# Moving the last-trip normalise and ReLU of the vector-summed slices from the scalar engine to the vector engine

A Trainium2 kernel in raw Bass, reviewed for correctness before it was run.

## The reference

~~~python
import numpy as np
import jax
import jax.numpy as jnp
def _softmax(x, axis=-1):
    return jax.nn.softmax(x, axis=axis)
def _gelu(x):
    return jax.nn.gelu(x, approximate=True)
def _silu(x):
    return jax.nn.silu(x)
def _sigmoid(x):
    return jax.nn.sigmoid(x)
def _layernorm(x, axis=-1, eps=1e-05):
    m = jnp.mean(x, axis=axis, keepdims=True)
    v = jnp.var(x, axis=axis, keepdims=True)
    return (x - m) / jnp.sqrt(v + eps)
def _scatter_add(tgt, idx, src, axis=0):
    return tgt.at[idx].add(src)
def _segment_sum(src, seg, n):
    return jax.ops.segment_sum(src, seg, n)
kernel_name = 'mk_adj_preln_d1_adj_r2_5f6166'
def setup_inputs(seed: int=0):
    np.random.seed(seed)
    _w = jnp.asarray
    def _rec_inputs():
        import jax
        import jax.numpy as jnp
        _gk = jax.random.key(seed)
        x = 7.22e-05 + 1 * jax.random.normal(jax.random.fold_in(_gk, 1), (64, 128, 1024), jnp.float32)
        _a = jax.random.bernoulli(jax.random.fold_in(_gk, 2), 0.03125, (128, 128))
        _a = jnp.logical_or(_a, jnp.swapaxes(_a, -1, -2))
        _a = jnp.logical_or(_a, jnp.eye(128, dtype=bool))
        _af = _a.astype(jnp.float32)
        _af = _af * jax.random.uniform(jax.random.fold_in(_gk, 3), (128, 128), jnp.float32, 0.05, 0.27663)
        adj = _af
        return (x, adj)
    x, adj = _rec_inputs()
    def _L0_gnn_setup():
        import jax, jax.numpy as jnp
        import numpy as np
        N, B, T = (1024, 16, 128)
        key = jax.random.key(seed)
        k1, k2, k3, k4 = jax.random.split(key, 4)
        x = jax.random.normal(k1, (B, T, N), dtype=jnp.float32)
        weight = jax.random.normal(k2, (T, T), dtype=jnp.float32) * (1.0 / np.sqrt(T))
        bias = jax.random.normal(k3, (T,), dtype=jnp.float32) * 0.01
        u = jax.random.uniform(k4, (N * N, 2), dtype=jnp.float32, minval=1e-06, maxval=1.0 - 1e-06)
        gumbel = -jnp.log(-jnp.log(u))
        return {'x': x, 'weight': weight, 'bias': bias, 'gumbel': gumbel}
    _L0_gnn_all = _L0_gnn_setup()
    _L0_gnn_in = {k: v for k, v in _L0_gnn_all.items() if k in ('bias', 'gumbel')}
    del _L0_gnn_all
    return {'x': x, 'adj': adj, 'L0_gnn_bias': _L0_gnn_in['bias'], 'L0_gnn_gumbel': _L0_gnn_in['gumbel']}
def reference(x, adj, L0_gnn_bias, L0_gnn_gumbel):
    import jax
    import jax.numpy as jnp
    def _L0_gnn_ref(x, weight, bias, gumbel):
        import jax, jax.numpy as jnp
        import numpy as np
        N, B, T = (1024, 16, 128)
        xp = jnp.transpose(x, (2, 0, 1))
        n = xp.shape[0]
        xs = jax.lax.stop_gradient(xp)
        x_avg = xs.mean(axis=1)
        x_norm = x_avg / jnp.maximum(jnp.linalg.norm(x_avg, axis=-1, keepdims=True), 1e-12)
        sim = (x_norm @ x_norm.T + 1.0) * 0.5
        sim_flat = sim.reshape(-1)
        score0 = sim_flat + gumbel[:, 0]
        score1 = 1.0 - sim_flat + gumbel[:, 1]
        adj = (score0 > score1).astype(xp.dtype).reshape(n, n)
        adj_sym = jnp.clip(adj + adj.T, 0.0, 1.0)
        nmask = jnp.clip(adj_sym + jnp.eye(n, dtype=xp.dtype), 0.0, 1.0)
        common = nmask @ nmask.T
        max_common = common.max()
        valid = adj_sym * (common > 1.0).astype(xp.dtype) > 0
        struct = jnp.where(valid, common / max_common * common, 0.0)
        W = adj * struct
        deg = W.sum(axis=0)
        dinv = jnp.where(deg > 0, deg ** (-0.5), 0.0)
        Wn = dinv[:, None] * W * dinv[None, :]
        xw = jnp.einsum('nbt,to->nbo', xp, weight)
        out = jnp.einsum('sd,sbt->dbt', Wn, xw) + bias
        return jnp.transpose(out, (1, 2, 0))
    h = jnp.maximum(_layernorm(x, axis=-1), 0.0)
    x = x + _L0_gnn_ref(h, adj, L0_gnn_bias, L0_gnn_gumbel)
    return x
_drawn_inputs = setup_inputs
def setup_inputs(seed=0):
    import zlib
    import numpy as np
    out = dict(_drawn_inputs(seed))
    spreads = {}
    factors = {'L0_gnn_bias': 6.683, 'L0_gnn_gumbel': 5.902}
    for name, (base, spread) in spreads.items():
        noise = np.random.default_rng([zlib.crc32(name.encode()), seed]).standard_normal(out[name].shape)
        drawn = base * np.exp(spread * noise) if base else spread * noise
        out[name] = jnp.asarray(drawn.astype(out[name].dtype))
    for name, factor in factors.items():
        out[name] = (out[name] * factor).astype(out[name].dtype)
    return out
~~~

## The kernel before

This version passed the check below.

Parts that the change does not touch are left out, as marked.

~~~python
from contextlib import ExitStack
import concourse.bass as bass
from concourse import mybir
ALU = mybir.AluOpType
ACT = mybir.ActivationFunctionType
AX_X = mybir.AxisListType.X
F32 = mybir.dt.float32
F16 = mybir.dt.float16
BF16 = mybir.dt.bfloat16
P = 128
BODY1 = 16
KEPT = (0, 8)
KEEP_AFTER = (4, 15)
POOL_SUMS = (0, 3, 6, 8, 12)
VECTOR_SUMS = (10, 12, 14)
NORM_GROUPS = ((0, 2), (2, 2), (4, 4), (8, 4), (12, 2), (14, 2))
BODY = 8
RESIDENT = 0
GUMBEL_SLOTS = 7
GUMBEL_AFTER = (1, 5, 9, 13)
SUMMED = 3
EPS = 1e-5
NORM_MIN = 1e-12
TINY = 1e-30
COMMON_SCALE = 0.125
W_SCALE = 1024.0
Y_SCALE = 256.0
def gnn_kernel(nc, x, adj, bias, gumbel, out):
    B, T, N = x.shape
    C = N // P
    H = 512
    TRIPS1, TRIPS = B // BODY1, B // BODY
    NG, HS = len(NORM_GROUPS), 8
    PAIRS = BODY // 2
    HC = C // 2
    NP, NT, NK = len(POOL_SUMS), BODY1 - len(POOL_SUMS), len(KEPT)
    TENSOR_SUMS = tuple(j for j in range(BODY1) if j not in POOL_SUMS)
    assert SUMMED == C - 5
    assert T == P and N == 2 * H and B % BODY == B % BODY1 == 0 and NK * TRIPS1 == TRIPS and PAIRS % 2 == 0 and RESIDENT == 0
    gumbel_rows = gumbel.rearrange("(c p d) g -> c p (d g)", p=P, d=N)
    bias_col = bias.rearrange("(t o) -> t o", o=1)
    with ExitStack() as ctx:
        def sb(name, shape, dt=F32):
            return ctx.enter_context(nc.sbuf_tensor(name, shape, dt))
        def sem(name):
            return ctx.enter_context(nc.semaphore(name))
# ... lines 47 to 65 left out
        stats = sb("stats", [P, 4, 12])
        moments = sb("moments", [P, BODY1, 2])
        var_eps = sb("var_eps", [P, 4])
        neg_mean = sb("neg_mean", [P, 4])
        eps = sb("eps", [P, 4])
        minus_one = sb("minus_one", [P, 4])
        neg_half = sb("neg_half", [P, C])
        rstd = sb("rstd", [P, B])
        nbias = sb("nbias", [P, B])
        norm2 = sb("norm2", [P, C])
        rnorm = sb("rnorm", [P, C])
# ... lines 77 to 89 left out
        S, sq, xn = (hring[:, k, :] for k in (0, 1, 3))
        x1 = ([xring[:, k, :] for k in range(8)] + [ybuf[:, k, :] for k in range(7)] + [obuf[:, 0, :]])
        gum7 = a16[:, :, :, :, :].bitcast(F32).rearrange("p k m c n -> p (k m c n)").rearrange(
            "p (r n) -> p r n", r=GUMBEL_SLOTS)
# ... lines 94 to 96 left out
        margin = g0
        h1 = [hring[:, k, :] for k in range(4)] + [zbuf[:, k, :] for k in (1, 2, 3)] + [obuf[:, 1, :]]
        acc = zbuf[:, 0, :]
        com2 = [ybuf[:, k, :] for k in range(4)]
# ... lines 101 to 110 left out
        ps = ctx.enter_context(nc.psum_tensor("ps", [P, 8, H], F32))
# ... lines 112 to 125 left out
        s_consts = sem("consts_loaded")
        s_x1 = [sem(f"x1_loaded{j}") for j in range(BODY1)]
        s_gum = [sem(f"gumbel_loaded{k}") for k in range(C)]
        s_x2 = [sem(f"x2_loaded{j}") for j in range(BODY)]
# ... lines 130 to 138 left out
        s_pchain = sem("pool_chain")
        s_norm = sem("norms_ready")
        s_h = sem("h_ready")
        s_hpe = sem("h_summed_by_tensor")
        s_hpool = sem("h_summed_by_pool")
        s_xw1 = sem("xw1_ready")
        s_xw1used = sem("xw1_stored")
        s_mine = sem("h_summed_by_vector")
        s_S = sem("S_ready")
        s_sq = sem("sq_ready")
# ... lines 149 to 191 left out
        block = ctx.enter_context(nc.Block())
        def norm_group(j):
            return [a + n > j for a, n in NORM_GROUPS].index(True)
        def a32(e):
            return (hring[:, e, :] if e < 4 else zbuf[:, e - 4, :] if e < C - 1 else ybuf[:, 6, :])
        CHUNKS = [c + HC * k for c in range(HC) for k in (0, 1)]
        LO, HI = slice(0, H), slice(H, N)
        GROUPS = ((0, 2), (2, 1), (3, 2), (5, 2))
        @block.sync
        def _(sp):
            for q in s_store:
                sp.sem_inc(q, 16)
            sp.dma_start(w[:], adj).then_inc(s_consts, 16)
            sp.dma_start(bias_sb[:], bias_col).then_inc(s_consts, 16)
            for j in range(BODY1):
                sp.dma_start(x1[j], x[j]).then_inc(s_x1[j], 16)
            def load1(i, j):
                sp.wait_ge(s_h, BODY1 * (i - 1) + j + 1)
                sp.dma_start(x1[j], x[BODY1 * i + j]).then_inc(s_x1[j], 16)
            def load_gumbel(c):
                sp.dma_start(gum[c], gumbel_rows[c]).then_inc(s_gum[c], 16)
            with sp.Fori(1, TRIPS1 - 1) as i:
                for j in range(BODY1):
                    load1(i, j)
            for j in range(BODY1):
                load1(TRIPS1 - 1, j)
                if j in GUMBEL_AFTER:
                    load_gumbel(GUMBEL_AFTER.index(j))
            for c in range(len(GUMBEL_AFTER), C):
                load_gumbel(c)
            sp.wait_ge(s_com, C)
# ... lines 223 to 225 left out
            def store_and_reload(i, j, more):
                sp.wait_ge(s_out, BODY * i + j + 1)
                sp.dma_start(out[BODY * i + j], o[j // 2 % 2][j % 2]).then_inc(s_store[j % 4], 16)
                if more:
                    sp.dma_start(xring[:, j, :], x[BODY * (i + 1) + j]).then_inc(s_x2[j], 16)
            with sp.Fori(0, TRIPS - 1) as i:
                for j in range(BODY):
                    store_and_reload(i, j, True)
# ... lines 234 to 238 left out
        def _(pool):
# ... lines 240 to 249 left out
            def norms(i, g):
                i, g = i + g // NG, g % NG
                a, n = NORM_GROUPS[g]
                done = 5 + 3 * (NG * i + g)
                pool.wait_ge(s_mom, BODY1 * i + a + n)
                nc.gpsimd.tensor_tensor(var_eps[:, 0:n], moments[:, a:a + n, 1], eps[:, 0:n],
                                        ALU.add).then_inc(s_pchain, 1)
                nc.gpsimd.tensor_tensor(neg_mean[:, 0:n], moments[:, a:a + n, 0], minus_one[:, 0:n],
                                        ALU.mult).then_inc(s_pchain, 1)
                pool.wait_ge(s_pchain, done + 2)
                r = rstd[:, bass.ds(BODY1 * i + a, n)]
                nc.gpsimd.tensor_tensor(r, var_eps[:, 0:n], neg_half[:, 0:n], ALU.pow).then_inc(s_pchain, 1)
                pool.wait_ge(s_pchain, done + 3)
                nc.gpsimd.tensor_tensor(nbias[:, bass.ds(BODY1 * i + a, n)], neg_mean[:, 0:n], r,
                                        ALU.mult).then_inc(s_norm, 1)
                pool.wait_ge(s_norm, NG * (i + 1) + g + 1)
            def add(i, j):
                k = POOL_SUMS.index(j)
                pool.wait_ge(s_h, BODY1 * i + j + 1)
                pool.wait_ge(s_hpool, NP * (i + 1) + k)
                nc.gpsimd.tensor_tensor(acc, acc, h1[j % HS], ALU.add).then_inc(s_hpool, 1)
            pool.sem_inc(s_hpool, NP)
            pool.sem_inc(s_norm, NG)
            def sums(i, more, except_for=()):
                for g, (a, n) in enumerate(NORM_GROUPS):
                    if more or g + 1 < NG:
                        norms(i, g + 1)
                    for j in range(a, a + n):
                        if j in POOL_SUMS and j not in except_for:
                            add(i, j)
            norms(0, 0)
            with pool.Fori(0, TRIPS1 - 1) as i:
                sums(i, True)
            sums(TRIPS1 - 1, False, VECTOR_SUMS)
            pool.wait_ge(s_n2s, 1)
            nc.gpsimd.tensor_tensor(rnorm[:], norm2[:], neg_half[:], ALU.pow).then_inc(s_rn, 1)
            for e in range(C):
                c = e // 2
                if e < C - 1:
                    pool.wait_ge(s_cm, e + 1)
                    pool.wait_ge(s_com2, e + 1)
                    nc.gpsimd.tensor_tensor(a32(e), com2[e % 4], cmask[e % 4], ALU.mult).then_inc(s_a32, 1)
                if e % 2 == 1:
                    pool.wait_ge(s_a32, e + 1)
                    if c >= 2:
                        pool.wait_ge(s_alo, 3 * (c - 1))
                    nc.gpsimd.tensor_tensor(t32[c % 2][:, 2, :], a32(e)[:, HI], a32(e - 1)[:, HI],
                                            ALU.subtract).then_inc(s_t3, 1)
                if 1 <= e < SUMMED:
                    pool.wait_ge(s_a32, e + 1)
                    if e >= 2:
                        pool.wait_ge(s_asum, e - 1)
                    nc.gpsimd.tensor_tensor(asum, a32(0) if e == 1 else asum, a32(e), ALU.add).then_inc(s_asum, 1)
            pool.wait_ge(s_dchain, 4)
            nc.gpsimd.tensor_tensor(dinv_raw[:], degree[:], neg_half[:], ALU.pow).then_inc(s_pow, 1)
            for c, t in ((HC - 2, 2), (HC - 1, 0)):
                pool.wait_ge(s_ahi, 3 * c + 3)
                nc.gpsimd.tensor_tensor(a16[:, 1, 3 + t:7, c, :], t32[c % 2][:, t:4, :], a16[:, 0, 3 + t:7, c, :],
                                        ALU.subtract)
            with pool.Fori(0, TRIPS * PAIRS) as r:
                pool.wait_ge(s_z, 2 * r + 2)
                pool.wait_ge(s_y, 4 * r + 4)
                nc.gpsimd.tensor_tensor(z[:, 4, :], z[:, 0, :], z[:, 3, :], ALU.add).then_inc(s_zs, 1)
                pool.wait_ge(s_zs, 4 * r + 1)
                nc.gpsimd.tensor_tensor(z[:, 5, :], z[:, 4, :], z[:, 1, :], ALU.subtract).then_inc(s_zs, 1)
                nc.gpsimd.tensor_tensor(z[:, 6, :], z[:, 1, :], z[:, 0, :], ALU.subtract).then_inc(s_zs, 1)
                pool.wait_ge(s_zs, 4 * r + 2)
                nc.gpsimd.tensor_tensor(z[:, 7, :], z[:, 2, :], z[:, 5, :], ALU.subtract).then_inc(s_zs, 1)
        @block.scalar
        def _(act):
            def relu1(i, j):
                act.wait_ge(s_norm, NG * (i + 1) + norm_group(j) + 1)
                last = (j + BODY1 - HS) % BODY1
                trip = i + 1 if j >= HS else i
                if last in POOL_SUMS:
                    act.wait_ge(s_hpool, NP * trip + POOL_SUMS.index(last) + 1)
                else:
                    act.wait_ge(s_hpe, NT * trip + TENSOR_SUMS.index(last) + 1)
                t = BODY1 * i + j
                nc.scalar.activation(h1[j % HS], x1[j], ACT.Relu, bias=nbias[:, bass.ds(t, 1)],
                                     scale=rstd[:, bass.ds(t, 1)]).then_inc(s_h, 1)
            def keep(n):
                act.wait_ge(s_xw1, n + 1)
                nc.scalar.activation(xw_res[:, bass.ds(n, 1), :].rearrange("p a n -> p (a n)"),
                                     ps_xw1, ACT.Copy).then_inc(s_xw1used, 1)
            act.wait_ge(s_wchain, 5)
            nc.scalar.activation(w_unit[:], w_inv[:], ACT.Copy).then_inc(s_w, 1)
            act.sem_inc(s_xw1used, 1)
            with act.Fori(0, TRIPS1) as i:
                for j in range(BODY1):
                    relu1(i, j)
                    if j in KEEP_AFTER:
                        keep(NK * i + KEEP_AFTER.index(j))
            for half, m in enumerate((LO, HI)):
                act.wait_ge(s_S, half + 1)
                nc.scalar.activation(sq[:, m], S[:, m], ACT.Square, scale=1.0 / B).then_inc(s_sq, 1)
            for c in range(0, C, 2):
                act.wait_ge(s_sym, c + 1)
                nc.scalar.activation(nmask[:, c, :], ps_sym[c % 4], ACT.Sign,
                                     accum_out=row_count[:, c:c + 1]).then_inc(s_mask[0], 1)
            def high_a(c):
                act.wait_ge(s_a32, 2 * c + 2)
                nc.scalar.activation(a16[:, 0, 0, c, :], a32(2 * c)[:, LO], ACT.Copy).then_inc(s_ahi, 1)
                nc.scalar.activation(a16[:, 0, 1:3, c, :], a32(2 * c + 1).rearrange("p (a n) -> p a n", a=2),
                                     ACT.Copy).then_inc(s_ahi, 1)
            def high_t(c):
                act.wait_ge(s_ts, 3 * (c + 1))
                act.wait_ge(s_t3, c + 1)
                nc.scalar.activation(a16[:, 0, 3:7, c, :], t32[c % 2], ACT.Copy).then_inc(s_ahi, 1)
            for e in range(C):
                act.wait_ge(s_com, e + 1)
                if e >= 4:
                    act.wait_ge(s_a32, e - 3)
                nc.scalar.activation(com2[e % 4], ps_com[e % 3], ACT.Square,
                                     scale=COMMON_SCALE).then_inc(s_com2, 1)
                if e >= 2 and e % 2 == 0:
                    high_a(e // 2 - 1)
                if e >= 3 and e % 2 == 1:
                    high_t(e // 2 - 1)
            high_a(HC - 1)
            def relu2(i, q, b):
                i, q = i + q // PAIRS, q % PAIRS
                j = 2 * q + b
                if j == RESIDENT:
                    return
                n = (BODY - 1) * i + j - 1
                act.wait_ge(s_x2[j], 16 * (i + 1))
                act.wait_ge(s_hlo, n + 1)
                back = (3 if q == 1 else 2) if b == 0 else (1 if q == 0 else 2)
                act.wait_ge(s_xw2, n + 3 - back)
                t = BODY * i + j
                bias, scale = nbias[:, bass.ds(t, 1)], rstd[:, bass.ds(t, 1)]
                nc.scalar.activation(h32, xring[:, j, :], ACT.Relu, bias=bias, scale=scale).then_inc(s_h32, 1)
                nc.scalar.activation(h16[b][:, 0, :], xring[:, j, :], ACT.Relu, bias=bias,
                                     scale=scale).then_inc(s_hhi, 1)
            def y_high(i, q, g):
                i, q = i + q // PAIRS, q % PAIRS
                r = PAIRS * i + q
                if g == 0:
                    act.wait_ge(s_z, 2 * r + 1)
                    act.wait_ge(s_mm, 7 * (r + 1))
                elif g == 1:
                    act.wait_ge(s_z, 2 * r + 2)
                else:
                    act.wait_ge(s_zs, 4 * r + 2 * g - 2)
                a, n = GROUPS[g]
                nc.scalar.activation(y16[:, q % 2, 0, a:a + n, :], z[:, a + 1:a + 1 + n, :],
                                     ACT.Copy).then_inc(s_yhi, 1)
            def partial(i, q, k):
                r = PAIRS * i + q
                if k == 0:
                    act.wait_ge(s_store[2 * (q % 2)], 16 * ((PAIRS // 2) * i + q // 2 + 1))
                    act.wait_ge(s_store[2 * (q % 2) + 1], 16 * ((PAIRS // 2) * i + q // 2 + 1))
                if k == 1:
                    act.wait_ge(s_c22, r + 1)
                act.wait_ge(s_mm, 14 + 7 * r + (1, 2, 3, 5)[k])
                dst = (o[q % 2][0][:, 0:H], p5[:], o[q % 2][0][:, H:N], o[q % 2][1][:, H:N])[k]
                src = (ps_b, ps_d, ps_b, ps_b)[k][q % 2]
                nc.scalar.activation(dst, src, ACT.Copy).then_inc(s_v, 1)
            def act_pair(i, q, ahead1, ahead2):
# ... lines 410 to 423 left out
                if ahead1:
                    y_high(i, q + 1, 3)
            act.wait_ge(s_alo, 3 * 2)
            act.wait_ge(s_asum, SUMMED - 1)
            relu2(0, 0, 1)
            high_t(HC - 1)
# ... lines 430 to 434 left out
            y_high(0, 0, 3)
            with act.Fori(0, TRIPS - 1) as i:
                for q in range(PAIRS):
                    act_pair(i, q, True, True)
# ... lines 439 to 441 left out
        def _(pe):
            pe.sem_inc(s_hpe, NT)
            pe.sem_inc(s_mm, 14)
            pe.sem_inc(s_xw2, 2)
            pe.wait_ge(s_wabs, 1)
            pe.wait_ge(s_ident, 2)
# ... lines 448 to 461 left out
            pe.wait_ge(s_w, 1)
            def sums(i, except_for=()):
                for j in range(BODY1):
                    h = h1[j % HS]
                    if j in KEPT:
                        pe.wait_ge(s_h, BODY1 * i + j + 1)
                        pe.wait_ge(s_xw1used, NK * i + KEPT.index(j) + 1)
                        for c in range(C):
                            mm = nc.tensor.matmul(ps_xw1[:, c * P:(c + 1) * P], h[:, c * P:(c + 1) * P], w_unit[:],
                                                  start=True, stop=True, skip_group_check=True)
                        mm.then_inc(s_xw1, 1)
                    if j in TENSOR_SUMS and j not in except_for:
                        pe.wait_ge(s_h, BODY1 * i + j + 1)
                        for m in (LO, HI):
                            mm = nc.tensor.matmul(ps_avg[:, m], ident[:], h[:, m], start=False, stop=True,
                                                  skip_group_check=True)
                        mm.then_inc(s_hpe, 1)
            with pe.Fori(0, TRIPS1 - 1) as i:
                sums(i)
            sums(TRIPS1 - 1, VECTOR_SUMS)
            stay_awake(ps[:, 6, 2 * P:3 * P], 12)
            for c in range(C):
# ... lines 484 to 528 left out
            def degrees(e):
                if e == SUMMED - 1:
                    pe.wait_ge(s_asum, SUMMED - 1)
                else:
                    pe.wait_ge(s_a32, e + 1)
                src = asum if e == SUMMED - 1 else a32(e)
                for d in range(C):
                    mm = nc.tensor.matmul(ps_deg[:, d:d + 1], src[:, d * P:(d + 1) * P], ones[:, 0:1],
# ... lines 537 to 546 left out
            DEGREES_AFTER = {C - 3: (SUMMED - 1, SUMMED), C - 2: (C - 4,), C - 1: (C - 3, C - 2, C - 1)}
            for e, c in enumerate(CHUNKS):
                if e >= 3:
                    pe.wait_ge(s_com2, e - 2)
                for k in range(C):
                    if e == 0:
                        for n in {c % 2, k % 2}:
                            pe.wait_ge(s_mask[n], max(c, k) // 2 + 1)
                    for m in range(2):
                        mm = nc.tensor.matmul(ps_com[e % 3][:, m * H:(m + 1) * H], nmask[:, k, c * P:(c + 1) * P],
# ... lines 557 to 591 left out
                product(q, 0, 0, ps_b, True)
                if ahead1:
                    xw_of(i, q + 1, 0)
                pe.wait_ge(s_y, 4 * r + 7)
                product(q, 3, 3, ps_d, True)
                pe.wait_ge(s_v, 4 * r + 1)
                product(q, 4, 4, ps_b, False)
                if ahead1:
                    xw_of(i, q + 1, 1)
                pe.wait_ge(s_y, 4 * r + 8)
                pe.wait_ge(s_v, 4 * r + 2)
                product(q, 6, 2, ps_d, False)
                pe.wait_ge(s_v, 4 * r + 3)
                product(q, 5, 5, ps_b, False)
                product(q, 1, 1, ps_a, True)
                pe.wait_ge(s_v, 4 * r + 4)
                product(q, 2, 6, ps_b, False)
            xw_of(0, 0, 1)
            pe.wait_ge(s_dchain, 10)
            for half in (0, 1):
                bcast(ps_rowf, row_f, half).then_inc(s_rowp, 1)
            with pe.Fori(0, TRIPS - 1) as i:
                for q in range(PAIRS):
                    pe_pair(i, q, True)
            for q in range(PAIRS):
                pe_pair(TRIPS - 1, q, q + 1 < PAIRS)
        @block.vector
        def _(dve):
            dve.sem_inc(s_c, 6)
            dve.sem_inc(s_y, 4)
            dve.sem_inc(s_hlo, 1)
            dve.sem_inc(s_c22, 1)
            nc.vector.memset(zeros[:], 0.0).then_inc(s_wchain, 1)
            dve.wait_ge(s_consts, 32)
            nc.vector.scalar_tensor_tensor(out=w_abs[:], in0=w[:], scalar=-1.0, in1=w[:], op0=ALU.mult,
                                           op1=ALU.max).then_inc(s_wabs, 1)
            dve.wait_ge(s_wsum, 1)
            nc.vector.tensor_scalar(w_inv[:], ps_w[:, 0:P], TINY, None, ALU.max).then_inc(s_wchain, 1)
            nc.vector.tensor_scalar(w_sum[:], ps_w[:, P:P + 1], TINY, None, ALU.max).then_inc(s_wchain, 1)
            dve.wait_ge(s_wchain, 3)
            nc.vector.reciprocal(w_unit[:], w_inv[:]).then_inc(s_wchain, 1)
            dve.wait_ge(s_wchain, 4)
            nc.vector.scalar_tensor_tensor(out=w_inv[:], in0=w_unit[:], scalar=W_SCALE, in1=w[:], op0=ALU.mult,
                                           op1=ALU.mult).then_inc(s_wchain, 1)
            dve.wait_ge(s_wchain, 5)
            nc.vector.tensor_copy(w16[:, 0, :], w_inv[:]).then_inc(s_wchain, 1)
            dve.wait_ge(s_wchain, 6)
            nc.vector.tensor_tensor(w16[:, 1, :], w_inv[:], w16[:, 0, :], ALU.subtract).then_inc(s_wchain, 1)
            with dve.Fori(0, TRIPS1) as i:
                for q in range(BODY1 // 2):
                    for j in (2 * q, 2 * q + 1):
                        dve.wait_ge(s_x1[j], 16 * (i + 1))
                        for m in range(2):
                            nc.vector.bn_stats(stats[:, j % 4, 6 * m:6 * m + 6],
                                               x1[j][:, m * H:(m + 1) * H]).then_inc(s_bn, 1)
                    dve.wait_ge(s_norm, NG * i + norm_group(2 * q) + 1)
                    dve.wait_ge(s_bn, 2 * (BODY1 * i + 2 * q) + 4)
                    dve.sem_inc(s_bnseen, 1)
                    for j in (2 * q, 2 * q + 1):
                        nc.vector.bn_aggr(moments[:, j, :], stats[:, j % 4, :]).then_inc(s_mom, 1)
            def margin_of(c):
                dve.wait_ge(s_gum[c], 16)
                nc.vector.tensor_tensor(margin[c], g1[c], g0[c], ALU.subtract).then_inc(s_margin, 1)
            margin_of(0)
            mine = h1[VECTOR_SUMS[0] % HS]
            dve.wait_ge(s_h, B - BODY1 + VECTOR_SUMS[0] + 1)
            for n, j in enumerate(VECTOR_SUMS[1:]):
                dve.wait_ge(s_h, B - BODY1 + j + 1)
                if n >= 1:
                    dve.wait_ge(s_mine, n)
                nc.vector.tensor_tensor(mine, mine, h1[j % HS], ALU.add).then_inc(s_mine, 1)
                if n == 0:
                    margin_of(1)
            mine_pool = sum(j in POOL_SUMS for j in VECTOR_SUMS)
            dve.wait_ge(s_mine, len(VECTOR_SUMS) - 1)
            dve.wait_ge(s_hpool, NP * (TRIPS1 + 1) - mine_pool)
            nc.vector.tensor_tensor(mine, mine, acc, ALU.add).then_inc(s_mine, 1)
            dve.wait_ge(s_mine, len(VECTOR_SUMS))
            dve.wait_ge(s_hpe, NT * (TRIPS1 + 1) - len(VECTOR_SUMS) + mine_pool)
            for m in (LO, HI):
                nc.vector.tensor_tensor(S[:, m], ps_avg[:, m], mine[:, m], ALU.add).then_inc(s_S, 1)
            margin_of(2)
            margin_of(3)
            dve.wait_ge(s_n2, 1)
            nc.vector.tensor_scalar(norm2[:], ps_norm, NORM_MIN ** 2, None, ALU.max).then_inc(s_n2s, 1)
            margin_of(4)
            for half, m in enumerate((LO, HI)):
                dve.wait_ge(s_bc, half + 1)
                dve.wait_ge(s_S, half + 1)
                nc.vector.scalar_tensor_tensor(out=xn[:, m], in0=S[:, m], scalar=1.0 / B, in1=ps_bc[:, m],
                                               op0=ALU.mult, op1=ALU.mult).then_inc(s_xn, 1)
            for c in range(C):
                if c >= 1 and c + 4 < C:
                    margin_of(c + 4)
                dve.wait_ge(s_sim, c + 1)
                dve.wait_ge(s_margin, c + 1)
                nc.vector.tensor_tensor(adjm[:, c, :], ps_sim[c % 2], margin[c], ALU.is_gt).then_inc(s_adj, 1)
            for c in range(1, C, 2):
                dve.wait_ge(s_sym, c + 1)
                nc.vector.tensor_scalar(nmask[:, c, :], ps_sym[c % 4], 1.0, 0.0, ALU.min, ALU.add,
                                        accum_out=row_count[:, c:c + 1]).then_inc(s_mask[1], 1)
            for k in (0, 1):
                dve.wait_ge(s_mask[k], C // 2)
            nc.vector.tensor_reduce(col2[:, 0:1], row_count[:], AX_X, ALU.max).then_inc(s_colmax, 1)
            def top_of(n):
                dve.wait_ge(s_topT, n + 1)
                nc.vector.tensor_reduce(top[:, n:n + 1], ps_top[0:1, 0:P], AX_X, ALU.max).then_inc(s_top, 1)
            def ts(c):
                t = t32[c % 2]
                dve.wait_ge(s_a32, 2 * c + 2)
                if c >= 2:
                    dve.wait_ge(s_alo, 3 * (c - 1))
                a11, a12, a21, a22 = (a32(2 * c + k)[:, m] for k in (0, 1) for m in (LO, HI))
                nc.vector.tensor_tensor(t[:, 0, :], a12, a11, ALU.subtract).then_inc(s_ts, 1)
                dve.wait_ge(s_ts, 3 * c + 1)
                nc.vector.tensor_tensor(t[:, 1, :], a22, t[:, 0, :], ALU.subtract).then_inc(s_ts, 1)
                dve.wait_ge(s_ts, 3 * c + 2)
                nc.vector.tensor_tensor(t[:, 3, :], a21, t[:, 1, :], ALU.subtract).then_inc(s_ts, 1)
            def low_a11(c):
                dve.wait_ge(s_ahi, 3 * c + 1)
                nc.vector.tensor_tensor(a16[:, 1, 0, c, :], a32(2 * c)[:, LO], a16[:, 0, 0, c, :],
                                        ALU.subtract).then_inc(s_alo, 1)
            def low_a2(c):
                dve.wait_ge(s_ahi, 3 * c + 2)
                nc.vector.tensor_tensor(a16[:, 1, 1:3, c, :], a32(2 * c + 1).rearrange("p (a n) -> p a n", a=2),
                                        a16[:, 0, 1:3, c, :], ALU.subtract).then_inc(s_alo, 1)
            def low_t(c):
                dve.wait_ge(s_ahi, 3 * c + 3)
                nc.vector.tensor_tensor(a16[:, 1, 3:7, c, :], t32[c % 2], a16[:, 0, 3:7, c, :],
                                        ALU.subtract).then_inc(s_alo, 1)
            def h_low(i, q, b):
                i, q = i + q // PAIRS, q % PAIRS
                j = 2 * q + b
                if j == RESIDENT:
                    return
                n = (BODY - 1) * i + j - 1
                dve.wait_ge(s_h32, n + 1)
                dve.wait_ge(s_hhi, n + 1)
                nc.vector.tensor_tensor(h16[b][:, 1, :], h32, h16[b][:, 0, :], ALU.subtract).then_inc(s_hlo, 1)
            for e, c in enumerate(CHUNKS):
                dve.wait_ge(s_com2, e + 1)
                if e >= 4:
                    dve.wait_ge(s_a32, e - 3)
                nc.vector.scalar_tensor_tensor(out=cmask[e % 4], in0=com2[e % 4], scalar=COMMON_SCALE ** 2,
                                               in1=adjm[:, c, :], op0=ALU.is_gt, op1=ALU.mult).then_inc(s_cm, 1)
                if e == 0:
                    top_of(0)
                if e == 1:
# ... lines 740 to 743 left out
                    dve.wait_ge(s_dchain, 2)
                    nc.vector.tensor_scalar(small[:, 1:2], small[:, 0:1], COMMON_SCALE ** -2, None,
                                            ALU.mult).then_inc(s_dchain, 1)
                if e >= 2 and e % 2 == 0:
                    ts(e // 2 - 1)
# ... lines 749 to 754 left out
            nc.vector.tensor_tensor(a32(C - 1), com2[(C - 1) % 4], cmask[(C - 1) % 4],
                                    ALU.mult).then_inc(s_a32, 1)
            low_a11(HC - 2)
            low_a2(HC - 2)
# ... lines 759 to 762 left out
            dve.wait_ge(s_dsum, C - SUMMED + 1)
            nc.vector.tensor_scalar(degree[:], ps_deg, small[:, 1:2], TINY, ALU.mult, ALU.max).then_inc(s_dchain, 1)
            nc.vector.tensor_scalar(has_deg[:], ps_deg, 0.0, None, ALU.is_gt).then_inc(s_dchain, 1)
            ts(HC - 1)
            dve.wait_ge(s_pow, 1)
            dve.wait_ge(s_dchain, 5)
            nc.vector.tensor_tensor(dinv[:], dinv_raw[:], has_deg[:], ALU.mult).then_inc(s_dchain, 1)
            dve.wait_ge(s_dchain, 6)
            nc.vector.tensor_reduce(col2[:, 1:2], dinv[:], AX_X, ALU.max).then_inc(s_colmax, 1)
            top_of(1)
            h_low(0, 0, 1)
            dve.wait_ge(s_topb, 2)
            nc.vector.tensor_scalar(top_b[:, 1:2], ps_top[:, P:P + 1], TINY, None, ALU.max).then_inc(s_dchain, 1)
            dve.wait_ge(s_dchain, 7)
            nc.vector.reciprocal(small[:, 2:3], top_b[:, 1:2]).then_inc(s_dchain, 1)
            dve.wait_ge(s_dchain, 8)
            nc.vector.tensor_scalar(u[:], dinv[:], small[:, 2:3], Y_SCALE / W_SCALE, ALU.mult, ALU.mult).then_inc(s_u, 1)
            nc.vector.tensor_scalar(small[:, 3:4], top_b[:, 1:2], small[:, 1:2], 1.0 / Y_SCALE,
                                    ALU.mult, ALU.mult).then_inc(s_dchain, 1)
            dve.wait_ge(s_dchain, 9)
            nc.vector.tensor_scalar(row_f[:], dinv[:], small[:, 3:4], None, ALU.mult).then_inc(s_dchain, 1)
            dve.wait_ge(s_u, 1)
            def z_of(i, q, b):
# ... lines 786 to 789 left out
                if j == RESIDENT:
                    src = xw_res[:, bass.ds(i, 1), :].rearrange("p a (m c t) -> p (a m) c t", m=2, c=HC)
                else:
                    dve.wait_ge(s_xw2, (BODY - 1) * i + j + 2)
                    src = ps_xw2.rearrange("p (m c t) -> p m c t", m=2, c=HC)
                dst = z[:, 1:3, :] if b == 0 else z[:, 0:4:3, :]
                nc.vector.tensor_tensor(dst.rearrange("p m (c t) -> p m c t", c=HC), src,
                                        u[:].rearrange("p (m c) -> p m c", m=2).unsqueeze(3).broadcast_to(
                                            [P, 2, HC, P]), ALU.mult).then_inc(s_z, 1)
            def y_low(i, q, g):
                i, q = i + q // PAIRS, q % PAIRS
# ... lines 801 to 804 left out
            def scale(dst, src, cols):
                return nc.vector.scalar_tensor_tensor(out=dst, in0=src, scalar=w_sum[:, 0:1], in1=row_fb[:, cols],
                                                      op0=ALU.mult, op1=ALU.mult)
            def finish(i, q, b):
                j, ob = 2 * q + b, o[q % 2][b]
                dve.wait_ge(s_x2[j], 16 * (i + 1))
                nc.vector.scalar_tensor_tensor(out=ob, in0=ob, scalar=bias_sb[:, 0:1], in1=xring[:, j, :],
                                               op0=ALU.add, op1=ALU.add).then_inc(s_out, 1)
            def dve_pair(i, q, ahead1, ahead2):
                r = PAIRS * i + q
# ... lines 815 to 825 left out
                dve.wait_ge(s_v, 4 * r + 3)
                nc.vector.tensor_tensor(o0[:, HI], ps_d[q % 2], o0[:, HI], ALU.add).then_inc(s_c, 1)
                if ahead2:
                    h_low(i, q + 2, 1)
                if ahead1:
                    y_low(i, q + 1, 2)
                dve.wait_ge(s_v, 4 * r + 4)
                nc.vector.tensor_tensor(o1[:, HI], o1[:, HI], p5[:], ALU.add).then_inc(s_c22, 1)
                dve.wait_ge(s_c22, r + 2)
                scale(o1[:, HI], o1[:, HI], HI).then_inc(s_scaled, 1)
                dve.wait_ge(s_mm, 14 + 7 * r + 6)
                nc.vector.tensor_tensor(o0[:, LO], ps_a[q % 2], o0[:, LO], ALU.add).then_inc(s_c, 1)
                if ahead1:
                    y_low(i, q + 1, 3)
# ... lines 840 to 859 left out
            dve.wait_ge(s_rowf, 1)
            with dve.Fori(0, TRIPS - 1) as i:
                for q in range(PAIRS):
                    dve_pair(i, q, True, True)
            for q in range(PAIRS):
                dve_pair(TRIPS - 1, q, q + 1 < PAIRS, q + 2 < PAIRS)
_INS = ["x", "adj", "L0_gnn_bias", "L0_gnn_gumbel"]
_OUTS = [((64, 128, 1024), "float32")]
def kernel(**inputs):
    import numpy as _np
    import concourse.bacc as _bacc
    from concourse import mybir as _mybir
    from concourse.bass_utils import run_bass_kernel_spmd as _run
    nc = _bacc.Bacc("TRN2", target_bir_lowering=False, num_devices=1)
    arrays, args = {}, []
    for name in _INS:
        a = _np.ascontiguousarray(inputs[name])
        arrays[f"in_{name}_dram"] = a
        args.append(nc.dram_tensor(f"in_{name}_dram", a.shape, _mybir.dt.from_np(a.dtype), kind="ExternalInput").ap())
    for i, (shape, dtype) in enumerate(_OUTS):
        dt = _mybir.dt.from_np(_np.dtype(dtype))
        args.append(nc.dram_tensor(f"out_{i}_dram", shape, dt, kind="ExternalOutput").ap())
    gnn_kernel(nc, *args)
    r = _run(nc, [arrays], core_ids=[0])
    got = tuple(r.results[0][f"out_{i}_dram"] for i in range(len(_OUTS)))
    return got[0]
~~~

## The change

In the last trip of the first pass, slices 10, 12 and 14 are needed only in the vector engine's own partial sum, so the scalar engine no longer has to produce their ReLU. The scalar loop is split into three looped trips and an unrolled last one. That last trip skips these slices and advances `s_h` by one for each, so the later counts keep their meaning. The vector engine normalises `x1[j]` in place with `rstd` and `nbias`, then clamps it and accumulates it into `mine`, which shortens the scalar engine's tail.

~~~diff
--- before.py
+++ after.py
@@ -334,13 +334,19 @@
                                      ps_xw1, ACT.Copy).then_inc(s_xw1used, 1)
             act.wait_ge(s_wchain, 5)
             nc.scalar.activation(w_unit[:], w_inv[:], ACT.Copy).then_inc(s_w, 1)
             act.sem_inc(s_xw1used, 1)
-            with act.Fori(0, TRIPS1) as i:
+            def relus(i, except_for=()):
                 for j in range(BODY1):
-                    relu1(i, j)
+                    if j in except_for:
+                        act.sem_inc(s_h, 1)
+                    else:
+                        relu1(i, j)
                     if j in KEEP_AFTER:
                         keep(NK * i + KEEP_AFTER.index(j))
+            with act.Fori(0, TRIPS1 - 1) as i:
+                relus(i)
+            relus(TRIPS1 - 1, VECTOR_SUMS)
             for half, m in enumerate((LO, HI)):
                 act.wait_ge(s_S, half + 1)
                 nc.scalar.activation(sq[:, m], S[:, m], ACT.Square, scale=1.0 / B).then_inc(s_sq, 1)
             for c in range(0, C, 2):
@@ -653,21 +659,26 @@
                 dve.wait_ge(s_gum[c], 16)
                 nc.vector.tensor_tensor(margin[c], g1[c], g0[c], ALU.subtract).then_inc(s_margin, 1)
             margin_of(0)
             mine = h1[VECTOR_SUMS[0] % HS]
-            dve.wait_ge(s_h, B - BODY1 + VECTOR_SUMS[0] + 1)
-            for n, j in enumerate(VECTOR_SUMS[1:]):
-                dve.wait_ge(s_h, B - BODY1 + j + 1)
-                if n >= 1:
-                    dve.wait_ge(s_mine, n)
-                nc.vector.tensor_tensor(mine, mine, h1[j % HS], ALU.add).then_inc(s_mine, 1)
+            dve.wait_ge(s_hpe, NT * TRIPS1 + TENSOR_SUMS.index(VECTOR_SUMS[0] - HS) + 1)
+            for n, j in enumerate(VECTOR_SUMS):
+                t = B - BODY1 + j
+                dve.wait_ge(s_norm, NG * TRIPS1 + norm_group(j) + 1)
+                nc.vector.tensor_scalar(x1[j], x1[j], rstd[:, t:t + 1], nbias[:, t:t + 1], ALU.mult,
+                                        ALU.add).then_inc(s_mine, 1)
+                dve.wait_ge(s_mine, 2 * n + 1)
                 if n == 0:
+                    nc.vector.tensor_scalar(mine, x1[j], 0.0, None, ALU.max).then_inc(s_mine, 1)
                     margin_of(1)
+                else:
+                    nc.vector.scalar_tensor_tensor(out=mine, in0=x1[j], scalar=0.0, in1=mine, op0=ALU.max,
+                                                   op1=ALU.add).then_inc(s_mine, 1)
             mine_pool = sum(j in POOL_SUMS for j in VECTOR_SUMS)
-            dve.wait_ge(s_mine, len(VECTOR_SUMS) - 1)
+            dve.wait_ge(s_mine, 2 * len(VECTOR_SUMS))
             dve.wait_ge(s_hpool, NP * (TRIPS1 + 1) - mine_pool)
             nc.vector.tensor_tensor(mine, mine, acc, ALU.add).then_inc(s_mine, 1)
-            dve.wait_ge(s_mine, len(VECTOR_SUMS))
+            dve.wait_ge(s_mine, 2 * len(VECTOR_SUMS) + 1)
             dve.wait_ge(s_hpe, NT * (TRIPS1 + 1) - len(VECTOR_SUMS) + mine_pool)
             for m in (LO, HI):
                 nc.vector.tensor_tensor(S[:, m], ps_avg[:, m], mine[:, m], ALU.add).then_inc(s_S, 1)
             margin_of(2)
~~~

## The check

The check is the build for the chip, then a run in the instruction-level simulator with its race detector on. The run must end, and the outputs must be finite and agree with the reference within bounds. The ways it can end:

A. it passes
B. a data race: two accesses to the same memory (SBUF, PSUM or DRAM) that nothing orders, a PSUM bank conflict among them
C. a semaphore race: a wait that different increments can meet, or an increment or clear that is not ordered with a wait and can change what the wait sees
D. deadlock or hang: instructions wait on each other for ever, whether the build finds the cycle, the simulator stops, or the run times out
E. NaN or inf turns up in an output or on the way
F. wrong values: finite, but they differ from the reference by more than the check allows
G. a read of memory that was never written or still holds another tile's data, or an access out of bounds
H. the build refuses the kernel: no space, an operand or instruction that the hardware rules do not allow, or a check of the builder such as low-precision accumulation
I. the chip stops the program with an error

## The review, before the run

**Least trusted: `act.sem_inc(s_h, 1)` in `relus`.**
- Until now every increment of `s_h` came from a completing `activation(...).then_inc(s_h, 1)`. A count of n therefore meant that the first n ReLUs had landed.
- The new increment is a sequencer instruction with no wait before it. The Trainium skill's PSUM page says that such an instruction waits only for earlier ones to be dispatched, so its increment is not a completion signal.

Numbers for the last trip (48 counts from earlier trips):
- After slices 0..8, `s_h` is 57. ACT dispatches `relu1(3, 9)` and at once runs the `sem_inc` for slice 10.
- PE waits `s_h >= 58` before it reads `h1[1]` for slice 9. Either the completion of ReLU 9 or the `sem_inc` can supply count 58. If the latter comes first, PE reads `h1[1]` while ACT is writing it.
- Slice 11 (wait for 60) is exposed to the `sem_inc` of slice 12. Slice 13 (wait for 62) is exposed to that of slice 14.
- With ReLUs 8 and 9 both queued, even the wait for 57, used by Pool's `add` and the kept matmul, can be met early.
- Only the wait for 64 is unambiguous, because it needs all sixteen increments.
- Nothing on ACT waits on `s_h` before the `sem_inc`. The visible older uses are safer: initial credits, or `dve.sem_inc(s_bnseen, 1)`, which follows `dve.wait_ge(s_bn, ...)`. The kernel's many same-engine waits also show that program order is not treated as completion.

**Checked and safe:**
- `mine` is `h1[2]`. Its last reader is PE's slice 2. The new wait on `s_hpe` is 44 + 1 + 1 = 46, the value that `relu1(3, 10)` used. Pool and the kept matmuls do not read slot 2 in that trip.
- `rstd` and `nbias`: the waits on `s_norm` are 28, 29 and 30 for groups 3, 4 and 5, as in `relu1`. Pool waits for `rstd` before it issues `nbias`.
- In-place `x1[j]` is ybuf 2, 4 and 6. The DVE loop waited for the load through `s_x1` and for the `bn_stats` reads through `s_bn`. ACT no longer reads these slices in this trip, and SP loads nothing more into them in this pass.
- Later reuse, such as `com2[2]` on ybuf 2: ACT first waits on `s_S`, which DVE raises after its `s_mine` waits.
- `s_mine`: 1 and 2 for slice 10, 3 and 4 for slice 12, 5 and 6 for slice 14. The waits at 3 and 5 also cover the previous write of `mine`. Then come the wait at 6, the add of `acc` as 7, and the wait at 7.
- `s_hpe` ends at 11 + 33 + 9 = 53 and the wait is for 53. `s_hpool` ends at 5 + 15 + 4 = 24 and the wait is for 24.
- Dropping DVE's `s_h` waits loses no slot ordering, because `s_hpe >= 53` includes PE's slice 15, which waits for `s_h >= 64`.
- SP's load waits stop at 48, before the first `sem_inc`.
- Total `s_h` is still 64, and `keep` still runs after slices 4 and 15. The DVE wait depends on PE, ACT and Pool work that needs nothing from DVE after its statistics loop, so no cycle appears.
- Operands: both pointer scalars are `[P, 1]` fp32, and `scalar_tensor_tensor` matches forms already used. Fp32 in place over identical addresses is sound.
- Numerics: multiply, add and max form the same function as Relu with scale and bias. Only rounding differs, with a small risk at the adjacency threshold.

The counts all balance, so a hang is unlikely. The fault is which increment meets a wait. It should be reported as a semaphore race, or else as the data race on `h1[1]` that follows. A pass would need the checker to order `sem_inc` behind in-flight activations.

Chances: A 0.23, B 0.19, C 0.51, D 0.01, E 0.01, F 0.02, G 0.01, H 0.01, I 0.01.

Forecast: C

## The result

The version failed with a semaphore race.

~~~text
SemaphoreRace: Activation (I-1098) increments semaphore 147:h_ready from 58 to 59 and is not ordered after PE (I-1732)'s wait for it >= 53, which can be met by Activation (I-1080) (incremented it to 53) and also by this update: on hardware the wait may pass after either.
~~~

## The repair

A later version passed the same check. Against the failing version:

~~~diff
--- before.py
+++ after.py
@@ -331,21 +331,19 @@
             def keep(n):
                 act.wait_ge(s_xw1, n + 1)
                 nc.scalar.activation(xw_res[:, bass.ds(n, 1), :].rearrange("p a n -> p (a n)"),
                                      ps_xw1, ACT.Copy).then_inc(s_xw1used, 1)
             act.wait_ge(s_wchain, 5)
             nc.scalar.activation(w_unit[:], w_inv[:], ACT.Copy).then_inc(s_w, 1)
             act.sem_inc(s_xw1used, 1)
             def relus(i, except_for=()):
                 for j in range(BODY1):
-                    if j in except_for:
-                        act.sem_inc(s_h, 1)
-                    else:
+                    if j not in except_for:
                         relu1(i, j)
                     if j in KEEP_AFTER:
                         keep(NK * i + KEEP_AFTER.index(j))
             with act.Fori(0, TRIPS1 - 1) as i:
                 relus(i)
             relus(TRIPS1 - 1, VECTOR_SUMS)
             for half, m in enumerate((LO, HI)):
                 act.wait_ge(s_S, half + 1)
                 nc.scalar.activation(sq[:, m], S[:, m], ACT.Square, scale=1.0 / B).then_inc(s_sq, 1)
@@ -463,27 +461,28 @@
             def bcast(dst, col, half):
                 for c in range(half * HC, (half + 1) * HC):
                     mm = nc.tensor.matmul(dst[:, c * P:(c + 1) * P], col[:, c:c + 1].broadcast_to([P, P]), ident[:],
                                           start=True, stop=True, skip_group_check=True)
                 return mm
             pe.wait_ge(s_w, 1)
             def sums(i, except_for=()):
                 for j in range(BODY1):
                     h = h1[j % HS]
+                    skipped = sum(v < j for v in except_for)
                     if j in KEPT:
-                        pe.wait_ge(s_h, BODY1 * i + j + 1)
+                        pe.wait_ge(s_h, BODY1 * i + j + 1 - skipped)
                         pe.wait_ge(s_xw1used, NK * i + KEPT.index(j) + 1)
                         for c in range(C):
                             mm = nc.tensor.matmul(ps_xw1[:, c * P:(c + 1) * P], h[:, c * P:(c + 1) * P], w_unit[:],
                                                   start=True, stop=True, skip_group_check=True)
                         mm.then_inc(s_xw1, 1)
                     if j in TENSOR_SUMS and j not in except_for:
-                        pe.wait_ge(s_h, BODY1 * i + j + 1)
+                        pe.wait_ge(s_h, BODY1 * i + j + 1 - skipped)
                         for m in (LO, HI):
                             mm = nc.tensor.matmul(ps_avg[:, m], ident[:], h[:, m], start=False, stop=True,
                                                   skip_group_check=True)
                         mm.then_inc(s_hpe, 1)
             with pe.Fori(0, TRIPS1 - 1) as i:
                 sums(i)
             sums(TRIPS1 - 1, VECTOR_SUMS)
             stay_awake(ps[:, 6, 2 * P:3 * P], 12)
             for c in range(C):
~~~

## Which parts matter

Each of these was run through the same check:

- only the part of the repair at lines 340 to 342 (from `if j in except_for:`) of the failing version: deadlocked ("DeadlockException: Deadlock detected! / simulate(): machine quiescent with 59 timeline(s) still parked — deadlock: /   core 0 I-1110: parked on SemWait { wait: SyncWait { sync_type: semaphore, id: 153, ant_name: Some("S_ready"), wait_mode: sem_ge_imm, wait_value: Some(1), wait_reg: None }, receive_overhead_ns: 8 }")
- only the part of the repair at lines 472 to 473 (from `if j in KEPT:`) of the failing version: failed with a semaphore race, as before
- the repair without its part at lines 340 to 342 (from `if j in except_for:`) of the failing version: failed with a semaphore race, as before
- the repair without its part at lines 480 to 480 (from `pe.wait_ge(s_h, BODY1 * i + j + 1)`) of the failing version: deadlocked ("DeadlockException: Deadlock detected! / simulate(): machine quiescent with 59 timeline(s) still parked — deadlock: /   core 0 I-1110: parked on SemWait { wait: SyncWait { sync_type: semaphore, id: 153, ant_name: Some("S_ready"), wait_mode: sem_ge_imm, wait_value: Some(1), wait_reg: None }, receive_overhead_ns: 8 }")

## Why

**The fault.** The line is `act.sem_inc(s_h, 1)` in `relus`. Every other visible increment of `s_h` rides on a ReLU through `.then_inc(s_h, 1)` and fires when that ReLU completes. This one hangs on no engine instruction, and no wait on ACT holds it until all the earlier ReLUs are done.

**The message, counted out.** Three looped trips leave `s_h` at 48. In the last trip slices 0 to 9 bring it to 58, so "from 58 to 59" is the `sem_inc` standing in for slice 10. PE's wait for 53 is `BODY1 * i + j + 1` with i = 3 and j = 4. The increment to 53 is the ReLU of slice 4.

What the code guarantees when that `sem_inc` runs is only 52:
- `relu1(3, 8)` waits for `s_norm` 28, which is Pool's norm group 3 of the last trip.
- Pool issues that group after `add(3, 3)`, which waits for `s_h` 52.
- Nothing on ACT before that `sem_inc` waits for the ReLUs of slices 4 to 9.

With 52 reached, either ReLU 4 or the `sem_inc` can supply count 53. PE's wait for slice 4 may then pass while `h1[4]` is unfinished. This count agrees with 53 being the wait named, though the checker's own rule is not shown.

In the earlier version ReLU increments also followed a waiting PE unordered, for example 53 to 54, and that passed. What is new is an increment that is not bound to a ReLU's completion.

**The repair.** Lines 340 to 342 remove the `sem_inc`. Each count of `s_h` is again a finished ReLU, so this cures the fault and does not merely silence the check. Leaving this part out keeps the race, even with the rest applied.

Removing it alone deadlocks. The last-trip counts become 59, 60 and 61 for slices 11, 13 and 15, while PE still waits for 60, 62 and 64. In code order:
1. ACT finishes `relus` and stands at the wait for `s_S` 1, the parked instruction the tool prints. Nothing left on it increments `s_h`.
2. PE passes 60 late, after ReLU 13, then stands at 62 for slice 13. `s_h` stops at 61.
3. DVE stands before the writes of `S`, waiting for `s_hpe` 53. PE has brought it only to 44 + 7 = 51.

So ACT waits for DVE, DVE for PE, and PE for a count of `s_h` that no instruction still to run supplies.

Line 480 subtracts `skipped`, so PE waits for 59, 60 and 61. Without it the repair deadlocks in the same way.

The part at lines 472 to 473 defines `skipped`, which line 480 needs. Its subtraction in the `KEPT` wait is zero in every call, because slices 0 and 8 precede 10. Alone, this part leaves the race. The repair without it was not run.

Pool needs no change: its last-trip adds are slices 0, 3, 6 and 8, with waits of at most 57. SP's waits stop at 48.

The DVE arithmetic, the `s_mine` counts and the in-place normalisation of `x1[j]` have nothing to do with the fault. The repair leaves them unchanged.

**Not settled.** The run reports one race. Whether the checker would also have reported waits 54 to 58, those around slices 12 and 14, or a data race on `h1`, is not shown. Keeping the `sem_inc` behind an ACT wait for the preceding count was not run.

## On a chip

Probably yes. The Trainium skill's page "PSUM — Partial Sum Buffer" says a sequencer instruction waits only for earlier engine instructions to be dispatched, so the `sem_inc` may fire while ReLUs are still running and PE could sum or multiply an `h1` slot that holds old or partly written data, giving wrong sums with no error. This rests on that page and on the code; no chip run is shown, and how often the timing would allow it is open.

## The review in hindsight

The forecast was right, and so was the line. The deciding step was to see that a count of `s_h` had always meant a completed ReLU and that the new increment is "a sequencer instruction with no wait before it", then to check that "Nothing on ACT waits on `s_h` before the `sem_inc`".

The worked window was too narrow. "After slices 0..8, `s_h` is 57" takes those ReLUs as finished, and the review extends the exposure back only to the wait for 57. The tool named 53. Following the guarantee backwards would have shown it: `relu1(3, 8)` needs norm group 3, Pool issues that after `add(3, 3)`, and that add waits for 52. So six ReLUs, slices 4 to 9, could be outstanding.

For the same reason "Only the wait for 64 is unambiguous" goes too far, since the waits up to 52 are already covered when the `sem_inc` runs.

## What to carry to other kernels

When a change skips work but keeps a semaphore's count with a bare `sem_inc`, check whether earlier increments of that semaphore come from engine completions that may still be in flight. Find the highest count guaranteed at that point; every wait above it that the increment can help to meet is suspect. It is cleaner to drop the increment and lower the waits behind the skipped work, but both must go together: here dropping it without lowering PE's waits deadlocked.
